# A change to a kernel

A Trainium2 kernel in raw Bass. Each change is traced through the code before it is run; then its result is given, and at the end why.

## The inputs

From the reference program:

~~~python
kernel_name = 'mk_cond_resid_d4_seqx_r4_44df15'
~~~

The reference program's inputs, by name, type and shape:

~~~text
x: float32 [8, 512, 256]
cond_1024: float32 [8, 256]
L0_cond_Wx: float32 [256, 256]
L0_cond_Wh: float32 [256, 256]
L0_cond_b: float32 [256]
L1_cond_Wx: float32 [256, 1024]
L1_cond_Wh: float32 [256, 1024]
L1_cond_b: float32 [1024]
L2_cond_w_q: float32 [256, 256]
L2_cond_b_q: float32 [256]
L2_cond_w_k: float32 [256, 256]
L2_cond_b_k: float32 [256]
L2_cond_w_v: float32 [256, 256]
L2_cond_b_v: float32 [256]
L2_cond_w_o: float32 [256, 256]
L2_cond_b_o: float32 [256]
L2_cond_w_f1: float32 [256, 1024]
L2_cond_b_f1: float32 [1024]
L2_cond_w_f2: float32 [1024, 256]
L2_cond_b_f2: float32 [256]
L2_cond_w_ada: float32 [256, 1536]
L2_cond_b_ada: float32 [1536]
L3_cond_gate_w: float32 [768, 4]
L3_cond_gate_b: float32 [4]
L3_cond_time_w: float32 [256, 8]
L3_cond_time_b: float32 [8]
L3_cond_ew1: float32 [4, 256, 1024]
L3_cond_eb1: float32 [4, 1024]
L3_cond_ew2: float32 [4, 1024, 256]
L3_cond_eb2: float32 [4, 256]
L3_cond_sw1: float32 [256, 1024]
L3_cond_sb1: float32 [1024]
L3_cond_sw2: float32 [1024, 256]
L3_cond_sb2: float32 [256]
~~~

## The kernel

This version passes the check below. Parts that the changes do not touch are left out, as marked.

~~~python
import itertools
import math
from contextlib import ExitStack
import numpy as np
import concourse.bass as bass
from concourse import mybir
fp32 = mybir.dt.float32
fp16 = mybir.dt.float16
bf16 = mybir.dt.bfloat16
u32 = mybir.dt.uint32
ALU = mybir.AluOpType
ACT = mybir.ActivationFunctionType
AX = mybir.AxisListType
P = 128
NB, T, D = 8, 512, 256
KC = D // P
CH = 16
NCH = T // CH
H, HD = 16, 16
FF = 1024
FC = FF // P
E, TOPK = 4, 2
NQ = T // P
EPS = 1e-7
MAXT = float(np.float32(1.0 - 1e-5))
ATMAX = math.atanh(MAXT)
# ... lines 27 to 31 left out
STEPS = (1 + TOPK) * FC
LEAD, HIDDEN, IN_NEXT = 3, 5, STEPS - 3
SPLIT_ACT, SPLIT_B = [(0, 0), (0, 2), (1, 0)], [(0, 1), (0, 3), (1, 1), (1, 2), (1, 3)]
class Signal:
    def __init__(self, nc, ctx, name, per=1):
        self.sem, self.per = ctx.enter_context(nc.semaphore(name)), per
    def at(self, round_, n=None):
        return self.sem, round_ * self.per + (self.per if n is None else n)
class Chain:
    def __init__(self, nc, ctx, name):
        self.sem, self.n = ctx.enter_context(nc.semaphore(name)), 0
    def link(self, ins):
        ins.then_inc(self.sem, 1)
        self.n += 1
        return ins
class Recurrence:
# ... lines 48 to 52 left out
    def __init__(self, nc, ctx, mem):
        sb = lambda n, s, d=fp32: mem.enter_context(nc.sbuf_tensor(n, s, d))
        self.banks = []
        def ps(n, w):
            self.banks.append(mem.enter_context(nc.psum_tensor(n, [P, 512], fp32))[:, :])
            return self.banks[-1][:, 0:w]
        self.XX = [sb(f"XX_{c}", [P, KC, CH * 2 * NB]) for c in range(3)]
        self.x1, self.x2 = ([sb(f"{n}_{par}", [P, KC, CH * NB]) for par in range(2)] for n in ("x1c", "x2c"))
        self.wx, self.wh = sb("wx", [P, KC, 4, D + D // 4]), sb("wh", [P, KC, 4, D + D // 4])
        self.bias = sb("bias", [P, D + D // 4])
# ... lines 63 to 70 left out
        self.sem = {n: ctx.enter_context(nc.semaphore(n)) for n in self.SIGNALS}
def recurrences(nc, R, F, Q, A, W):
    sem, LAG, SLOTS, PIECES = R.sem, R.LAG, R.SLOTS, T // 4
# ... lines 74 to 121 left out
                pe.wait_ge(sem["x1"], q + 1)
# ... lines 123 to 216 left out
                    dve.tensor_tensor(by_step(piece_of(R.x1, q)), halves(inputs(4 * q, 4))[:, :, :, 0, :], four_slots(4 * q, 0), ALU.add).then_inc(sem["x1"], 1)
# ... lines 218 to 250 left out
            act.dma_start(R.bias[:, O_R], A["bias"][:, O_R]).then_inc(sem["ld_bias"], 16)
# ... lines 252 to 269 left out
            act.dma_start(R.bias[:, 0:192], A["bias"][:, 0:192]).then_inc(sem["ld_bias"], 16)
# ... lines 271 to 353 left out
            F.stored(sp)
class Weights:
    def __init__(self, nc, ctx, A):
# ... lines 357 to 363 stand in the diff
            self.loads += self.pieces(self.of[name], A[name], shape)
        for name, width in (("bo", D), ("bf2", D), ("sb2", D)):
            self.of[name] = sb("W_" + name, [P, width])
# ... lines 367 to 372 left out
        self.vt = sb("vt", [P, NQ, H, 2 * HD])
        self.ones, self.half, self.mhalf = sb("ones_", [P, P]), sb("half", [P, 3 * H]), sb("mhalf", [P, NQ])
    @staticmethod
    def pieces(dst, src, shape):
        if len(shape) == 2 or shape[2] <= D:
            rows = 1 if shape[-1] == D else shape[1]
            return [(dst[:, k:k + rows], src[:, k:k + rows]) for k in range(0, shape[1], rows)]
        return [(dst[:, k, c:c + D], src[:, k, c:c + D]) for k in range(shape[1]) for c in range(0, shape[2], D)]
class AttentionInputs:
# ... lines 382 to 386 left out
    def __init__(self, nc, ctx, mem, A, W, x_dram, qkv_dram, ada_dram, mod_dram, last_rows):
        sb = lambda n, s: mem.enter_context(nc.sbuf_tensor(n, s, fp32))
        self.A, self.W = A, W
# ... lines 390 to 394 left out
        self.rows = sb("rows", [P, 2, D])
        self.x, self.z, self.zT = [sb(f"xr_{i}", [P, D + 1]) for i in range(2)], sb("zr", [P, D]), sb("zrT", [P, KC, P])
        self.zT_last, self.zT_first, self.s1_first = sb("zrT_last", [P, KC, P]), sb("zrT_first", [P, KC, P]), sb("s1_first", [P, 1])
        self.dump, self.qkv = sb("dumpr", [P, D]), sb("qkvr", [P, 3 * D])
        self.st6, self.mv, self.S = sb("st6r", [P, 6]), sb("mvr", [P, 2]), sb("Sr", [P, 16])
        self.minus, self.root = sb("minus", [P, 1]), sb("root", [P, 1])
        self.psA, self.psB = (mem.enter_context(nc.psum_tensor(n, [P, 512], fp32)) for n in ("psA", "psB"))
# ... lines 402 to 408 left out
    def at(self, name, chunk, n=None):
        return self.sig[name].at(chunk, n)
# ... lines 411 to 421 left out
    def load_conditioning(self, sp, j):
        cols = slice(2 * j * D, 2 * (j + 1) * D)
        for k in range(KC):
            sp.dma_start(self.wada[:, k, cols], self.A["w_ada"][:, k, cols]).then_inc(self.wada_in, 16)
    def load_products(self, sp, n):
        cols = slice(n * D, (n + 1) * D)
# ... lines 428 to 449 left out
        at = (c - self.GATHERED) * CH
# ... lines 451 to 499 left out
        at = (c - self.GATHERED) * CH
# ... lines 501 to 518 left out
        C = self.vector
# ... lines 520 to 535 left out
        C, c = self.vector, NCH - 1
# ... lines 537 to 566 left out
    def row_factors(self, dve, c):
        C, nz, s1 = self.vector, self.S[:, 8:9], self.S[:, 11:12] if c == NCH - 1 else self.S[:, 13:14]
# ... lines 569 to 575 left out
        made = dve.scalar_tensor_tensor(s1, nz, ATMAX, s1, ALU.min, ALU.mult)
# ... lines 577 to 580 left out
    def last_outputs(self, dve, which, n, banks, tile):
        c, cols = NCH - 2 + which, slice(n * D, (n + 1) * D)
# ... lines 583 to 597 left out
    def last_biased(self, pool, n, scaled):
        cols = slice(n * D, (n + 1) * D)
# ... lines 600 to 675 left out
    def vector_engine(self, dve):
        C = self.vector
        m, d, k, small, e, s1 = (self.S[:, i:i + 1] for i in (1, 5, 6, 9, 10, 13))
        def slot(i):
# ... lines 680 to 687 left out
            if i in (15, 19, 23):
                j = (i - 15) // 4
                dve.wait_ge(self.ada_ps, j + 1)
                bank, cols = (self.psB, self.psA)[j % 2], slice(j * 512, (j + 1) * 512)
# ... lines 692 to 699 left out
            for c, o in self.chunks(i):
# ... lines 701 to 717 left out
                if o in (23, 27, 31):
# ... lines 719 to 724 left out
                    cols = slice(third * D, (third + 1) * D)
                    self.raise_(dve.scalar_tensor_tensor(self.qkv[:, cols], self.psB[:, 0:D], s1, self.bqkv[:, cols], ALU.mult, ALU.add), "qkv_out")
        return slot
    def gpsimd_engine(self, pool, Q):
        W, C, S = self.W, self.gpsimd, self.S
        n, m, a, t, y, d, k, rn, nz, rstd, zz = (S[:, i:i + 1] for i in (0, 1, 2, 3, 4, 5, 6, 7, 8, 14, 15))
        half, mhalf = W.half[:, 0:1], W.mhalf[:, 0:1]
        def link(ins):
            C.link(ins)
            pool.wait_ge(C.sem, C.n)
        both = lambda out, x, z, op: link(pool.tensor_tensor(out, x, z, op))
        scaled = lambda out, x, c0, c1: link(pool.tensor_scalar(out, x, c0, c1, ALU.mult, ALU.add))
# ... lines 737 to 789 left out
class FirstHeads:
# ... lines 791 to 795 left out
        self.M, self.F, self.banks = M, F, banks
        self.scratch = mem.enter_context(nc.sbuf_tensor("squares", [P, 3 * D], fp32))
        self.sem = {n: ctx.enter_context(nc.semaphore("q_" + n)) for n in self.SIGNALS}
# ... lines 799 to 801 left out
    def at(self, name, q, back=0):
        if name in self.MADE_BY_VECTOR:
            return self.sem["vector"], 19 * q + self.MADE_BY_VECTOR[name] - back + (4 if q == NQ - 1 else 0)
        return self.sem["scalar"], 7 * q + self.MADE_BY_SCALAR[name] - back + ((2 if name == "sq" else 4) if q == NQ - 1 else 0)
# ... lines 806 to 811 left out
        q, last = divmod(c, 8)
# ... lines 813 to 823 left out
    def high(self, act, q, j):
        a, half = divmod(j, 2)
        heads = slice(half * H // 2, (half + 1) * H // 2)
# ... lines 827 to 835 left out
    def scalar_end(self, act, scaled):
        q, S = NQ - 1, self.M.S
# ... lines 838 to 857 left out
    def factors(self, dve, q, step):
# ... lines 859 to 861 left out
        made = self.at("tot", q)[1] + (0, 2, 4, 6, 7, 8)[step]
# ... lines 863 to 882 left out
    def scaled(self, dve, q, a):
        dve.wait_ge(*self.at("head_f", q))
        hf = self.hs[:, 1, q, a * H:(a + 1) * H].unsqueeze(2).to_broadcast([P, H, HD])
        dve.tensor_tensor(self.qkv[:, q, a], self.qkv[:, q, a], hf, ALU.mult).then_inc(self.sem["vector"], 1)
    def low(self, dve, q, j):
        a, half = divmod(j, 2)
        heads = slice(half * H // 2, (half + 1) * H // 2)
        dst = self.spl[:, a, q, heads].rearrange("p h (s t) d -> p h s t d", t=2)
        hi, lo = [(dst[:, :, 0, :, :], dst[:, :, 1, :, :]), (dst[:, :, :, 0, :], dst[:, :, :, 1, :])][a]
# ... lines 892 to 927 left out
    def bank(self, n):
        return self.banks[n % 4].bitcast(fp16)
    def transposes(self, pe, lo, hi):
        if lo == 0:
            pe.wait_ge(*self.at("lo", NQ - 2))
        for n in range(lo, hi):
            a, hp2 = self.parts[n]
# ... lines 935 to 941 left out
    def kept_busy(self, pe, n):
        for _ in range(n):
            pe.matmul(self.F.psA[:, :], self.F.wqkv[:, 0, 0:P], self.F.wqkv[:, 1, 0:512], start=True, stop=True)
# ... lines 945 to 956 left out
    def moved(self, copy, engine, n, raises):
        a, hp2 = self.parts[n]
        early = slice(0, (NQ - 1) * P)
        engine.wait_ge(self.sem["tr"], n + 1)
        copy(self.M.splT[:, a, 2 * hp2:2 * hp2 + 2, early], self.bank(n).rearrange("p (j t) -> p j t", j=2)[:, :, early]).then_inc(self.sem[raises], 1)
    def last_moved(self, copy, engine, a, raises):
        engine.wait_ge(self.sem["tr"], 8 + a + 1)
        copy(self.M.splT[:, a, :, (NQ - 1) * P:], self.bank(a).rearrange("p (h t) -> p h t", t=P)).then_inc(self.sem[raises], 1)
class Norm:
    def __init__(self, rows, mv, st6, squares):
        self.mv, self.st6, self.squares = mv, st6, squares
        self.X2, self.s1, self.n_, self.m_, self.t0, self.t1, self.al = (rows[:, i, :] for i in range(7))
class Stage:
# ... lines 970 to 984 stand in the diff
        self.nc, self.W, self.modrow, self.gateb = nc, W.of, W.modrow, W.gateb
        self.vt, self.ones, self.half, self.mhalf, self.I16 = W.vt, W.ones, W.half, W.mhalf, W.I16
        self.exp_scratch = sb("exp_scratch", [P, 1])
        self.big = sb("big", [P, NQ * 3 * D])
        self.qkv = self.big[:, :].rearrange("p (q a h d) -> p q a h d", q=NQ, a=3, h=H)
        self.spl, self.splT = sb("spl", [P, 2, NQ, H, 4, HD], fp16), sb("splT", [P, 2, H // 2, T], fp16)
        self.last_rows = self.spl[:, 0].rearrange("p q h s d -> p (q h s d)").bitcast(fp32)[:, 0:3 * D]
        self.acc, self.S = sb("acc", [P, 8, NQ]), sb("S", [P, 25, NQ])
# ... lines 993 to 995 left out
    def place(self, nc, mem):
        sb = lambda n, s, d=fp32: mem.enter_context(nc.sbuf_tensor(n, s, d))
        self.PS = [mem.enter_context(nc.psum_tensor(f"bank{i}", [P, 2, 512], fp32)) for i in range(4)]
        self.ada25 = sb("ada25", [P, 4, D])
        self.ew1, self.ew2 = [sb(f"ew1_{i}", [P, KC, FF]) for i in range(TOPK)], [sb(f"ew2_{i}", [P, FC, D]) for i in range(TOPK)]
        self.x3, self.x3T = sb("x3", [P, NQ, D]), sb("x3T", [P, KC, T])
        self.hidden = sb("hidden", [P, HIDDEN, T])
        self.weighted = sb("weighted", [P, NQ, D])
        self.eb2, self.eb1 = [sb(f"eb2_{i}", [P, D]) for i in range(TOPK)], sb("eb1s", [P, TOPK, FC])
        self.rows = [sb(f"x_{par}", [P, NQ, D + 1]) for par in range(2)]
        self.x, self.X2 = [t[:, :, 0:D] for t in self.rows], [t[:, :, D] for t in self.rows]
# ... lines 1007 to 1018 stand in the diff
        self.wm = sb("wm", [P, TOPK, NQ])
    def of_heads(self, name, batch, n=None):
        return self.sig[name].at(batch - 1, n)
    def bank(self, i):
        return self.PS[i // 2][:, i % 2, :]
    def sem(self, name):
        return self.sig[name].sem
# ... lines 1026 to 1033 left out
def tensor_round(pe, M, b, front, experts):
    e, bank, W, I = b - 1, M.bank, M.W, M.W["I"]
    at = lambda name, round_, n=None: M.sig[name].at(round_, n)
    def up(i):
        n, m = divmod(i, FC)
        if i == 0:
            pe.wait_ge(*at("x3T_hi", e))
            pe.wait_ge(*at("x3T_lo", e))
        if i < 2 and front:
            pe.wait_ge(*at("oT", b, i + 3))
        if i >= 2:
            pe.wait_ge(*at("hidden", e, i - 1))
        if n and m == 0:
            pe.wait_ge(*at(f"ew_in_{n - 1}", e))
        for k in range(KC):
            last = pe.matmul(bank(4 + i % 2), M.expert(n)[0][:, k, m * P:(m + 1) * P], M.x3T[:, k, :], start=k == 0, stop=k == KC - 1)
        last.then_inc(M.sem("eup"), 1)
    def down(i, e=e):
        n, m = divmod(i, FC)
        pe.wait_ge(*at("hidden", e, i + 1))
# ... lines 1054 to 1063 left out
        last.then_inc(M.sem("edown"), 1)
    def last_downs():
        for q in range(NQ):
            for i in (STEPS - 2, STEPS - 1):
                if q == 0:
                    pe.wait_ge(*at("hidden", e, i + 1))
                last = pe.matmul(M.last_bank(q), M.hidden[:, i % HIDDEN, q * P:(q + 1) * P], M.expert(TOPK)[1][:, i % FC, :], start=False, stop=i == STEPS - 1, skip_group_check=True)
            last.then_inc(M.sem("edown"), 1)
    last_three = [(i, q) for i in range(IN_NEXT, STEPS) for q in range(NQ)]
    def down_of_last(parts):
        for i, q in parts:
            n, m = divmod(i, FC)
            if q == 0:
                pe.wait_ge(*at("hidden", e - 1, i + 1))
            last = pe.matmul(M.y_bank(q), M.hidden[:, i % HIDDEN, q * P:(q + 1) * P], M.expert(n)[1][:, m, :], start=False, stop=m == FC - 1, skip_group_check=True)
            if q == NQ - 1:
                last.then_inc(M.sem("edown"), 1)
# ... lines 1081 to 1087 left out
    def transposes(src, banks, done, made, round_):
        for q in range(NQ):
            pe.wait_ge(*at(made, round_, q + 1))
            for k in range(KC):
                last = pe.transpose(bank(banks[k])[:, q * P:(q + 1) * P], src[:, q, k * P:(k + 1) * P], I[:, :])
                if q == NQ - 1:
# ... lines 1094 to 1100 stand in the diff
            last = pe.transpose(bank(k)[:, q * P:(q + 1) * P], M.z[:, q, k * P:(k + 1) * P], I[:, :])
        last.then_inc(M.sem("tT_ps"), 1)
    def gate_logits(bk):
# ... lines 1104 to 1107 left out
        last.then_inc(M.sem("logits"), 1)
    def gate_factors(bk):
        pe.wait_ge(*at("g6", e))
        pe.matmul(bank(bk)[:, 0:3 * TOPK], M.ones[0:1, :], M.g6[:, :], start=True, stop=True).then_inc(M.sem("b6_ps"), 1)
# ... lines 1112 to 1119 stand in the diff
                if q == 0 and a == 1:
                    pe.wait_ge(*M.of_heads("splT_A" if hp2 in (0, 2) else "splT_B", batch, hp2 // 2 + 1))
                for j in range(2):
# ... lines 1123 to 1127 left out
    def scores(n):
        g, kc = units[n]
        for pr in range(2):
            if n:
                pe.wait_ge(*at("exps", b, 2 * (n - 1) + pr + 1))
            elif pr == 0 and b:
                pe.wait_ge(*M.of_heads("splT_B", b))
                pe.wait_ge(*M.of_heads("splT_A", b))
            for j in range(2):
                hp, rows = 2 * g + pr, slice(64 * j, 64 * j + 64)
                last = pe.matmul(bank(2 * pr + j), M.splT[rows, 1, hp, kc * P:(kc + 1) * P], M.splT[rows, 0, hp, :], start=True, stop=True)
            last.then_inc(M.sem("scores"), 1)
    def values(n):
        g, kc = units[n]
        pe.wait_ge(*at("exps", b, 2 * n + 2))
        if n == 0:
            if b:
                pe.wait_ge(*M.of_heads("vt", b))
            if experts:
                pe.wait_ge(*at("x3T_lo", e))
                pe.wait_ge(*at("x3T_hi", e))
# ... lines 1149 to 1164 left out
    if experts and e:
        pe.wait_ge(*at("hidden", e - 1))
        transposes(M.x1, (4, 5), "x3T_ps", "x_out", e)
    if front:
# ... lines 1169 to 1171 left out
        for n, (g, kc) in enumerate(units):
# ... lines 1173 to 1183 left out
                gate_factors(7)
            values(n)
            if kc in (1, 2) and g > 0:
# ... lines 1187 to 1192 stand in the diff
            down(0)
            up(3)
        output_transposes(1)
        if experts:
            up(4)
        pe.wait_ge(*at("tT_lo", b))
        pe.wait_ge(*at("tT_hi", b))
# ... lines 1200 to 1202 left out
        last.then_inc(M.sem("wo_ps"), 1)
        if experts:
            down(1)
# ... lines 1206 to 1213 stand in the diff
            kept_busy(1)
        transposes(M.z, (0, 1), "zsT_ps", "zs", b)
        if experts:
            down(FC + 2)
    else:
# ... lines 1219 to 1225 left out
        for i in range(IN_NEXT, STEPS - 2):
            down(i)
        last_downs()
# ... lines 1229 to 1257 stand in the diff
            split_transposes(0, b + 1)
        if experts:
            steps(STEPS - 3, STEPS - 1)
        if b + 1 < NB:
            split_transposes(1, b + 1)
        if not experts:
            pe.wait_ge(*at("pq", b, 2))
# ... lines 1265 to 1267 left out
def vector_round(dve, M, b, front, experts):
    e, bank, S, acc, hs, W, z = b - 1, M.bank, M.S, M.acc, M.hs, M.W, M.z
    at = lambda name, round_, n=None: M.sig[name].at(round_, n)
    f3 = lambda t: t.rearrange("p a b -> p (a b)")
    C, Gc = M.chain, M.gate_chain
    up = lambda ins, name: ins.then_inc(M.sem(name), 1)
# ... lines 1274 to 1279 left out
    def gate_input():
        for n, (lo, hi) in enumerate(SEGS):
            if n == 0:
                dve.wait_ge(*at("x3T_lo", e))
                dve.wait_ge(*at("x3T_hi", e))
# ... lines 1285 to 1294 left out
    def gate_logits(bk):
        dve.wait_ge(*at("logits", e))
# ... lines 1297 to 1303 left out
        up(dve.tensor_reduce(G(1, 1), G(0, E), AX.X, ALU.max, negate=True), "l_max")
# ... lines 1305 to 1352 left out
    def last_outputs(e):
        dve.wait_ge(*at("y", e))
        last = e == NB - 1
        for q in range(NQ):
            if last or q == 0:
                dve.wait_ge(*at("edown", e, STEPS - 1 + q if last else None))
# ... lines 1359 to 1373 left out
    def log_norm(N, batch):
        dve.wait_ge(*at("pow2", batch, 1))
# ... lines 1376 to 1383 left out
        up(dve.scalar_tensor_tensor(N.t0, N.m_, 1.0, N.t1, ALU.add, ALU.mult), "ratio2")
# ... lines 1385 to 1398 left out
    def normalise(N, za, shift, batch):
        dve.wait_ge(*at("pow2", batch, 2))
# ... lines 1401 to 1403 left out
            up(dve.scalar_tensor_tensor(za[:, q, :], za[:, q, :], N.t1[:, q:q + 1], shift, ALU.mult, ALU.add), "z2")
    def norm_ratio(N, batch):
# ... lines 1406 to 1414 stand in the diff
        for q in range(NQ):
            dve.wait_ge(*at("w", b, NQ * nth + q + 1))
            if q:
                dve.wait_ge(C.sem, C.n)
            C.link(dve.tensor_tensor_reduce(out=M.dump_dve[:, :], in0=xa[:, q, :], in1=M.w[:, q, :], scale=1.0, scalar=0.0,
                                            op0=ALU.mult, op1=ALU.add, accum_out=acc[:, 3, q:q + 1]))
    def mobius_factors(X2, nth):
        na, ca, t0, n2, th, be, XY, Y2, den, pp, rr, t1 = (S[:, i, :] for i in (8, 9, 10, 11, 12, 13, 14, 15, 16, 17, 18, 19))
        norms = S[:, 23:25, :]
        dve.wait_ge(*at("pow_m", b, nth + 1))
# ... lines 1425 to 1429 left out
        up(dve.tensor_scalar(n2, n2, EPS, None, ALU.max), "n2")
        dve.wait_ge(*at("n2", b, nth + 1))
# ... lines 1432 to 1434 left out
        dve.wait_ge(*at("tanh", b, nth + 1))
# ... lines 1436 to 1453 left out
        up(dve.tensor_tensor(pp, pp, t0, ALU.mult), "pq")
# ... lines 1455 to 1464 left out
    def head_sums(batch, q):
        dve.wait_ge(*M.of_heads("qkv_sq", batch, q + 1))
        ins = dve.tensor_reduce(hs[:, 0, q, :], M.hsq[:, q * 768:(q + 1) * 768].rearrange("p (h d) -> p h d", d=HD), AX.X, ALU.add)
        up(ins, "hss") if q == NQ - 1 else C.link(ins)
    hf, h4 = hs[:, 1], lambda t: t.rearrange("p q (a h) -> p q a h", h=H)
    def head_totals(batch):
        dve.wait_ge(C.sem, C.n)
        dve.wait_ge(*M.of_heads("hss", batch))
        up(dve.tensor_reduce(acc[:, 4:7, :].rearrange("p a q -> p q a"), h4(hs[:, 0]), AX.X, ALU.add), "ss_h")
    def head_factors(batch):
        ht, tn, tr = hs[:, 2], S[:, 20:23, :].rearrange("p a q -> p q a"), hs[:, 3, :, 0:3]
        dve.wait_ge(*M.of_heads("pow_h", batch))
        C.link(dve.tensor_scalar(tn, tn, EPS, None, ALU.max))
        dve.wait_ge(C.sem, C.n)
        C.link(dve.reciprocal(tr, tn))
        dve.wait_ge(C.sem, C.n)
        C.link(dve.tensor_scalar(tn, tn, ATMAX, TO_HEADS, ALU.min, ALU.mult))
        dve.wait_ge(C.sem, C.n)
        C.link(dve.tensor_tensor(tn, tn, tr, ALU.mult))
        csb = tn.unsqueeze(3).to_broadcast([P, NQ, 3, H])
        dve.wait_ge(C.sem, C.n)
        dve.wait_ge(*M.of_heads("h_sqrt", batch))
        C.link(dve.tensor_tensor(h4(ht), h4(ht), csb, ALU.mult))
        dve.wait_ge(C.sem, C.n)
        C.link(dve.tensor_scalar(f3(ht), f3(ht), EPS, None, ALU.max))
        dve.wait_ge(C.sem, C.n)
        C.link(dve.reciprocal(f3(hf), f3(ht)))
        dve.wait_ge(C.sem, C.n)
        C.link(dve.scalar_tensor_tensor(f3(hf), f3(ht), ATMAX, f3(hf), ALU.min, ALU.mult))
        dve.wait_ge(C.sem, C.n)
        up(dve.tensor_tensor(h4(hf), h4(hf), csb, ALU.mult), "head_f")
    def scaled(batch, q):
        dve.wait_ge(*M.of_heads("head_f", batch))
        for a in (0, 1):
            up(dve.tensor_tensor(M.qkv[:, q, a], M.qkv[:, q, a], h4(hf)[:, q, a, :].unsqueeze(2).to_broadcast([P, H, HD]), ALU.mult), "qk")
    def low_parts(batch, q):
        for a in (0, 1):
            dst = M.spl[:, a, q].rearrange("p h (s t) d -> p h s t d", t=2)
            hi = [dst[:, :, 0, :, :], dst[:, :, :, 0, :]][a]
            lo = [dst[:, :, 1, :, :], dst[:, :, :, 1, :]][a]
            dve.wait_ge(*M.of_heads("hi", batch, 2 * q + a + 1))
            up(dve.tensor_tensor(lo, M.qkv[:, q, a].unsqueeze(2).to_broadcast([P, H, 2, HD]), hi, ALU.subtract), "lo")
    def splT_moved(batch, a, hp2):
        dve.wait_ge(*M.of_heads("splT_ps", batch, 4 * a + hp2 + 1))
        up(dve.tensor_copy(M.splT[:, a, 2 * hp2:2 * hp2 + 2, :].rearrange("p j t -> p (j t)"), bank(hp2).bitcast(fp16)), "splT_B")
# ... lines 1510 to 1551 left out
    if experts:
        dve.wait_ge(*at("x3T_ps", e, 2))
        up(dve.tensor_copy(M.x3T[:, 1, :], bank(5)), "x3T_hi")
# ... lines 1555 to 1566 left out
    if front:
# ... lines 1568 to 1591 left out
        up(dve.tensor_copy(M.zT[:, 1, :], bank(1)), "tT_hi")
        dve.wait_ge(*at("pow_o", b))
        C.link(dve.tensor_scalar(S[:, 8, :], S[:, 8, :], EPS, None, ALU.max))
        C.link(clipped_ratio(S[:, 7, :], S[:, 8, :], S[:, 9, :], C))
        dve.wait_ge(*at("wo_ps", b))
# ... lines 1597 to 1603 stand in the diff
        dve.wait_ge(C.sem, C.n)
        statistics(N, M.x1, range(NQ))
        moments(N)
        centred(N, M.x1, z, M.ada25[:, 2, :], (0, 1))
        log_norm(N, b)
        normalise(N, z, M.ada25[:, 1, :], b)
        norm_ratio(N, b)
# ... lines 1611 to 1657 stand in the diff
    e, bank, S, acc, hs, W, z = b - 1, M.bank, M.S, M.acc, M.hs, M.W, M.z
    at = lambda name, round_, n=None: M.sig[name].at(round_, n)
    up = lambda ins, name: ins.then_inc(M.sem(name), 1)
    f3 = lambda t: t.rearrange("p a b -> p (a b)")
    def hidden(*chunks):
        if not experts:
            return
        for i in chunks:
            n, m = divmod(i, FC)
            act.wait_ge(*at("eup", e, i + 1))
            if i >= HIDDEN:
                act.wait_ge(*at("edown", e, i - HIDDEN + 1))
# ... lines 1670 to 1672 left out
    def outputs(n):
        if not experts:
            return
        act.wait_ge(*at("edown", e, (n + 1) * FC))
# ... lines 1677 to 1684 left out
    def heads_squared(batch, q):
        if q == 0:
            act.wait_ge(*M.of_heads("qkv_in", batch))
        up(act.activation(M.hsq[:, q * 768:(q + 1) * 768], M.qkv[:, q].rearrange("p a h d -> p (a h d)"), ACT.Square), "qkv_sq")
    def head_roots(batch):
        act.wait_ge(*M.of_heads("hss", batch))
        up(act.activation(f3(hs[:, 2]), f3(hs[:, 0]), ACT.Sqrt), "h_sqrt")
    def high_parts(batch, q):
        for a in (0, 1):
            dst = M.spl[:, a, q].rearrange("p h (s t) d -> p h s t d", t=2)
            hi = [dst[:, :, 0, :, :], dst[:, :, :, 0, :]][a]
            act.wait_ge(*M.of_heads("qk", batch, 2 * q + a + 1))
            up(act.copy(hi, M.qkv[:, q, a].unsqueeze(2).to_broadcast([P, H, 2, HD])), "hi")
    def mobius_squares(nth, between):
        for q in range(NQ):
            act.wait_ge(*at("a", b, NQ * nth + q + 1))
            squares(z, acc[:, 1, :], 0, q, "a_sq" if q == NQ - 1 else None)
        between()
        for q in range(NQ):
            act.wait_ge(*at("w", b, NQ * nth + q + 1))
            squares(M.w, acc[:, 2, :], 4, q, "w_sq" if q == NQ - 1 else None)
    def mobius_scaled(xa, nth):
        act.wait_ge(*at("pq", b, nth + 1))
        for q in range(NQ):
            up(act.activation(z[:, q, :], xa[:, q, :], ACT.Identity, scale=S[:, 17, q:q + 1]), "xp")
    def tanh(nth):
        act.wait_ge(*at("n2", b, nth + 1))
        up(act.activation(S[:, 12, :], S[:, 11, :], ACT.Tanh), "tanh")
    def logarithm(N, batch):
        act.wait_ge(*at("ratio2", batch))
        up(act.activation(N.t1, N.t0, ACT.Ln), "log2")
    def norm_squares(N, za, batch):
        for q in range(NQ):
            act.wait_ge(*at("z2", batch, q + 1))
# ... lines 1719 to 1727 stand in the diff
    if front and b:
        act.activation(M.exp_scratch[:, :], M.mhalf[:, 0:1], ACT.Exp)
    if experts and e:
        x3T_moved()
    if front:
        for n in range(H // 4 * NQ):
# ... lines 1734 to 1740 left out
            if n == 6 and experts:
                act.wait_ge(*at("l_max", e))
                up(act.activation(M.gr[:, 16:16 + E], M.gr[:, 0:E], ACT.Exp, bias=M.gr[:, 8:9]), "l_exp")
        hidden(0)
# ... lines 1745 to 1756 stand in the diff
        hidden(11, 12)
# ... lines 1758 to 1800 stand in the diff
        hidden(0, 1)
        act.wait_ge(*at("l_max", e))
        up(act.activation(M.gr[:, 16:16 + E], M.gr[:, 0:E], ACT.Exp, bias=M.gr[:, 8:9]), "l_exp")
# ... lines 1804 to 1808 left out
def gpsimd_round(pool, M, b, front, experts):
    e, S, acc = b - 1, M.S, M.acc
    at = lambda name, round_, n=None: M.sig[name].at(round_, n)
# ... lines 1812 to 1830 left out
    def mobius_power(nth):
        pool.wait_ge(*at("w_sq", b, nth + 1))
        power(S[:, 23:25, :], acc[:, 1:3, :], two_roots, at("a_sq", b, nth + 1), "pow_m")
    def head_values(batch):
        power(S[:, 20:23, :].rearrange("p a q -> p q a"), acc[:, 4:7, :].rearrange("p a q -> p q a"),
              M.half[:, 0:3 * NQ].rearrange("p (q a) -> p q a", a=3), M.of_heads("ss_h", batch), "pow_h")
        hf4 = M.hs[:, 1].rearrange("p q (a h) -> p q a h", h=H)
# ... lines 1838 to 1843 stand in the diff
        power(S[:, 8, :], acc[:, 7, :], root, at("ss_t", b), "pow_o")
        mobius_power(0)
        norm_powers(M.norm2, b, 1)
# ... lines 1847 to 1855 left out
def sync_round(sp, M, A, b, front, experts, x_dram, qkv_dram, ada_dram, out):
    e = b - 1
    at = lambda name, round_, n=None: M.sig[name].at(round_, n)
    rows = lambda batch, lo, hi: ada_dram[batch:batch + 1, lo * D:hi * D].rearrange("o n -> (o n)").partition_broadcast(P)
# ... lines 1860 to 1863 left out
    if b + 1 < NB and b:
        sp.wait_ge(*M.of_heads("lo", b))
        sp.wait_ge(*M.of_heads("vt", b))
    if b + 1 < NB:
        load_qkv(b + 1)
    if front:
        if b:
            sp.wait_ge(*at("w", b - 1))
        sp.dma_start(flat(M.ada25[:, :, :]), rows(b, 2, 6)).then_inc(M.sem("ada25_in"), 16)
        if b:
            sp.wait_ge(*at("x_out", b - 1))
        sp.dma_start(M.rows[b % 2][:, :, :], tokens(x_dram, b)).then_inc(M.sem("x_in"), 16)
# ... lines 1876 to 1892 left out
def program(nc, A, out):
    with ExitStack() as ctx:
# ... lines 1895 to 1897 left out
        W = Weights(nc, ctx, A)
        M = Stage(nc, ctx, W)
# ... lines 1900 to 1931 left out
def kernel(**inputs):
# ... lines 1933 to 1936 left out
    L2 = lambda n: f["L2_cond_" + n]
# ... lines 1938 to 1941 left out
    rows = lambda a: a.reshape(-1, P, a.shape[-1]).transpose(1, 0, 2)
    cols = lambda a: a.reshape(-1, P).T
    token = np.arange(T).reshape(NQ, P).T
    arrays = {
# ... lines 1946 to 1949 left out
        "bias": np.repeat(np.concatenate([figo(f["L1_cond_b"]), f["L0_cond_b"].reshape(4, D // 4)], axis=1), 32, axis=0),
        "I": np.eye(P, dtype=np.float32),
# ... lines 1952 to 1959 stand in the diff
        "eb2": L3("eb2"),
        "sw1": rows(L3("sw1")), "sb1": cols(L3("sb1")), "sw2": rows(L3("sw2")), "sb2": L3("sb2"),
# ... lines 1962 to 1969 left out
~~~

## The check

Each version is built for the chip and then run in the instruction-level simulator with its race detector on. The run must end, and the outputs must be finite and agree with the reference within bounds. A version can fail by a data race, a semaphore race, a deadlock, NaN or inf, wrong values, a read of memory that it has not written, or a refusal by the build. The simulator fills memory that was never written with NaN and refuses most reads of bytes that still belong to an earlier tile.

## Change 1, to the kernel above

~~~diff
--- before.py
+++ after.py
@@ -357,7 +357,7 @@
         sb = lambda n, s, d=fp32: ctx.enter_context(nc.sbuf_tensor(n, s, d))
         self.loads, self.loaded = [], ctx.enter_context(nc.semaphore("weights_loaded"))
         self.of = {}
-        for name, shape in (("wo", [P, KC, D]), ("wf1", [P, KC, FF]), ("wf2", [P, FC, D]),
+        for name, shape in (("wo", [P, KC, D]), ("wf", [P, FC, 2 * D]),
                             ("sw1", [P, KC, FF]), ("sw2", [P, FC, D]), ("gate_w", [P, 3 * KC, E]),
                             ("bf1", [P, FC]), ("sb1", [P, FC]), ("segs", [P, 3, NQ])):
             self.of[name] = sb("W_" + name, shape)
@@ -970,15 +970,15 @@
     SIGNALS = {
         "ada25_in": 16, "x_in": 16, "qkv_in": 16, "eb_in": 64, "ew_in_0": 32, "ew_in_1": 32, "out": 16,
         "splT_ps": 8, "scores": 32, "av": 16, "O_ps": 4, "tT_ps": KC, "wo_ps": 1,
-        "zsT_ps": KC, "u_ps": FC, "ff_ps": 1, "utot_ps": 1, "x3T_ps": KC, "logits": 1, "b6_ps": 1, "eup": STEPS, "edown": STEPS,
+        "zsT_ps": KC, "gram_ps": 4, "ff_ps": NQ, "x3T_ps": KC, "logits": 1, "b6_ps": 1, "eup": STEPS, "edown": STEPS,
         "log2": 1, "squares2": 1, "a_sq": 2, "w_sq": 2, "qkv_sq": NQ, "h_sqrt": 1,
-        "hi": 2 * NQ, "splT_A": 3, "exps": 32, "tT_lo": 1, "tanh": 2, "xp": 2 * NQ, "zsT_lo": 1, "u": FC, "u_sq": FC, "x3T_lo": 1,
+        "hi": 2 * NQ, "splT_A": 3, "exps": 32, "tT_lo": 1, "tanh": 2, "xp": 2 * NQ, "zsT_lo": 1, "gram": 5, "x3T_lo": 1,
         "l_exp": 1, "hidden": STEPS, "y_act": 2 * NQ,
         "ss2": 2, "hss": 1, "ss_h": 1, "ss_o": 4, "ss_t": 1, "ss_f": 1, "ratio2": 1, "z2": NQ,
         "head_f": 1, "qk": 2 * NQ, "lo": 2 * NQ, "splT_B": 5, "oT": 4, "O": 4,
-        "o_t": 4, "tT_hi": 1, "a": 2 * NQ, "w": 2 * NQ, "n2": 2, "pq": 2, "zs": NQ, "zsT_hi": 1, "u_ss": FC - 1, "x_out": NQ, "x3T_hi": 1,
+        "o_t": 4, "tT_hi": 1, "a": 2 * NQ, "w": 2 * NQ, "n2": 2, "pq": 2, "zs": NQ, "zsT_hi": 1, "ff_bias": NQ, "x_out": NQ, "x3T_hi": 1,
         "x3_moved": 1, "gate_in": 1, "l_max": 1, "idx": 1, "g6": 1, "b6": 1, "x3_bias": NQ, "x3_out": NQ,
-        "pow2": 3, "pow_h": 1, "root_o": 4, "pow_o": 1, "pow_f": 1, "pow_m": 2, "vt": NQ, "y": 2 * NQ,
+        "pow2": 3, "pow_h": 1, "root_o": 4, "pow_o": 1, "pow_f": 1, "pow_m": 2, "vt": NQ, "y": 2 * NQ, "wide": 1,
     }
     def __init__(self, nc, ctx, W):
         sb = lambda n, s, d=fp32: ctx.enter_context(nc.sbuf_tensor(n, s, d))
@@ -1007,12 +1007,12 @@
         self.x1, self.z, self.w = sb("x1", [P, NQ, D]), sb("z", [P, NQ, D]), sb("w_", [P, NQ, D])
         self.zT = sb("zT", [P, KC, T])
         self.pexp = sb("pexp", [P, 2, 4, 512])
-        self.uT = self.pexp[:, :, :, :].rearrange("p a b c -> p (a b) c")
+        self.gram, self.ff_rows, self.bias_square = sb("gram", [P, KC, 2 * D]), sb("ff_rows", [P, 2 * D]), sb("bias_square", [P, 1])
+        self.bias_wide = self.hidden[:, 0:2, :].rearrange("p a (m w) -> p (a m) w", w=P)
         halves = [self.spl[:, a].rearrange("p q h s d -> p (q h s d)").bitcast(fp32) for a in range(2)]
         self.oT, self.O = halves[0].rearrange("p (g t) -> p g t", g=H // 4), halves[1].rearrange("p (q h d) -> p q h d", q=NQ, h=H)
         self.hsq = self.spl[:, :, :, :, :, :].rearrange("p a q h s d -> p (a q h s d)").bitcast(fp32)
-        self.dump, self.dump_dve, self.uss = sb("dump", [P, 8, D]), sb("dump_dve", [P, D]), sb("uss", [P, T])[:, :]
-        self.usq = self.splT[:, :, :, :].rearrange("p a h t -> p (a h t)").bitcast(fp32).rearrange("p (m t) -> p m t", m=FC)
+        self.dump, self.dump_dve = self.pexp[:, 0, :, :].rearrange("p j (h d) -> p (j h) d", d=D), sb("dump_dve", [P, D])
         self.norm2 = Norm(self.S, sb("mv2", [P, NQ, 2]), sb("st62", [P, NQ, 6]), self.acc[:, 0, :])
         self.gin, self.gi, self.gr = sb("gin", [P, 3, KC]), sb("gi", [P, 3, KC]), sb("gr", [1, 64])
         self.gidx, self.g6, self.b6 = sb("gidx", [1, 8], u32), sb("g6", [1, 3 * TOPK]), sb("b6", [P, 3 * TOPK])
@@ -1094,7 +1094,19 @@
                     last.then_inc(M.sem(done), 1)
     def kept_busy(n):
         for _ in range(n):
-            pe.matmul(bank(4), W["wf1"][:, 0, 0:P], W["wf1"][:, 1, 0:T], start=True, stop=True)
+            pe.matmul(bank(4), W["wf"][:, 0, 0:P], W["wf"][:, 1, :], start=True, stop=True)
+    def gram(k):
+        for m in range(FC):
+            last = pe.matmul(bank(4 + k), W["wf"][:, m, D + k * P:D + (k + 1) * P], W["wf"][:, m, :], start=m == 0, stop=m == FC - 1)
+        last.then_inc(M.sem("gram_ps"), 1)
+    def gram_of_bias():
+        pe.wait_ge(*at("wide", b))
+        for m in range(FC):
+            last = pe.matmul(bank(6), M.bias_wide[:, m, :], W["wf"][:, m, :], start=m == 0, stop=m == FC - 1)
+        last.then_inc(M.sem("gram_ps"), 1)
+        for m in range(FC):
+            last = pe.matmul(bank(7)[:, 0:1], M.bias_wide[:, m, :], W["bf1"][:, m:m + 1], start=m == 0, stop=m == FC - 1)
+        last.then_inc(M.sem("gram_ps"), 1)
     def output_transposes(k):
         pe.wait_ge(*at("o_t", b, 2 * (k + 1)))
         for q in range(NQ):
@@ -1112,8 +1124,8 @@
     def split_transposes(a, batch):
         for hp2 in range(H // 4):
             v16 = bank(hp2).bitcast(fp16)
-            if a == 0 and hp2 in (0, 2):
-                pe.wait_ge(*at("a" if hp2 else "ss_f", batch - 1))
+            if a == 0:
+                pe.wait_ge(*at("ff_bias", batch - 1, hp2 + 1))
             for q in range(NQ):
                 if hp2 == 0:
                     pe.wait_ge(*M.of_heads("lo", batch, 2 * q + a + 1))
@@ -1187,6 +1199,8 @@
                 back(g - 1, range(2 * kc - 2, 2 * kc))
         output_transposes(0)
         back(H // 4 - 1)
+        if not experts:
+            gram(0)
         if experts:
             up(1)
             up(2)
@@ -1206,8 +1220,9 @@
             steps(LEAD + 2, FC + LEAD + 2)
             up(FC + LEAD + 2)
         if not experts:
-            pe.wait_ge(*at("ratio2", b))
-            kept_busy(2)
+            gram(1)
+            gram_of_bias()
+            pe.wait_ge(*at("gram", b))
             pe.wait_ge(*at("z2", b, 1))
             kept_busy(2)
             pe.wait_ge(*at("squares2", b))
@@ -1229,29 +1244,13 @@
     if front:
         pe.wait_ge(*at("zsT_lo", b))
         pe.wait_ge(*at("zsT_hi", b))
-        def second(m):
-            pe.wait_ge(*at("u", b, m + 1))
-            for q in range(NQ):
-                last = pe.matmul(bank(2 + q // 2)[:, (q % 2) * D:(q % 2 + 1) * D], M.uT[:, m, q * P:(q + 1) * P], W["wf2"][:, m, :],
-                                 start=(m == 0 and q % 2 == 0), stop=m == FC - 1, skip_group_check=True)
-            return last
-        for m in range(FC):
-            if m >= 2:
-                pe.wait_ge(*at("u", b, m - 1))
+        for q in range(NQ):
             for k in range(KC):
-                last = pe.matmul(bank(m % 2), W["wf1"][:, k, m * P:(m + 1) * P], M.zT[:, k, :], start=k == 0, stop=k == KC - 1)
-            last.then_inc(M.sem("u_ps"), 1)
-            if m:
-                second(m - 1)
+                last = pe.matmul(bank(q), M.zT[:, k, q * P:(q + 1) * P], M.gram[:, k, :], start=k == 0, stop=k == KC - 1)
+            last.then_inc(M.sem("ff_ps"), 1)
         if experts:
             up(FC + LEAD + 3)
-        second(FC - 1).then_inc(M.sem("ff_ps"), 1)
-        if experts:
             down(FC + 3)
-        pe.wait_ge(*at("u_ss", b))
-        for q in range(NQ):
-            last = pe.matmul(bank(0)[:, q:q + 1], M.uss[:, q * P:(q + 1) * P], M.ones[:, 0:1], start=q == 0, stop=True, skip_group_check=True)
-        last.then_inc(M.sem("utot_ps"), 1)
         if experts:
             steps(FC + LEAD + 4, STEPS - 3)
         if b + 1 < NB:
@@ -1406,9 +1405,9 @@
         dve.wait_ge(*at("pow2", batch, 3))
         C.link(dve.tensor_scalar(N.n_, N.n_, EPS, None, ALU.max))
         C.link(clipped_ratio(N.s1, N.n_, N.t0, C))
-    def mobius_products(banks, bias, gate, xa, nth):
-        for q in range(NQ):
-            up(dve.scalar_tensor_tensor(z[:, q, :], bank(banks[q // 2])[:, (q % 2) * D:(q % 2 + 1) * D], S[:, 7, q:q + 1], bias[:, :], ALU.mult, ALU.add), "a")
+    def mobius_products(made, bias, gate, xa, nth):
+        for q in range(NQ):
+            up(dve.scalar_tensor_tensor(z[:, q, :], made(q), S[:, 7, q:q + 1], bias[:, :], ALU.mult, ALU.add), "a")
         for q in range(NQ):
             dve.wait_ge(*at("a", b, NQ * nth + q + 1))
             up(dve.tensor_tensor(M.w[:, q, :], z[:, q, :], gate, ALU.mult), "w")
@@ -1597,7 +1596,7 @@
         dve.wait_ge(*at("ada25_in", b))
         dve.wait_ge(*at("x_in", b))
         dve.wait_ge(C.sem, C.n)
-        mobius_products((2, 3), W["bo"], M.ada25[:, 0, :], M.x[b % 2], 0)
+        mobius_products(lambda q: bank(2 + q // 2)[:, (q % 2) * D:(q % 2 + 1) * D], W["bo"], M.ada25[:, 0, :], M.x[b % 2], 0)
         mobius_factors(M.X2[b % 2], 0)
         mobius_sum(0)
         N = M.norm2
@@ -1611,47 +1610,58 @@
         dve.wait_ge(C.sem, C.n)
         for q in range(NQ):
             up(dve.tensor_scalar(z[:, q, :], z[:, q, :], N.s1[:, q:q + 1], None, ALU.mult), "zs")
+        if not experts:
+            dve.wait_ge(*at("gram", b))
+        for q in range(NQ):
+            dve.wait_ge(*at("zs", b, q + 1))
+            if q:
+                dve.wait_ge(C.sem, C.n)
+            C.link(dve.tensor_tensor_reduce(out=M.dump_dve[:, :], in0=z[:, q, :], in1=M.ff_rows[:, D:], scale=1.0, scalar=M.bias_square[:, :],
+                                            op0=ALU.mult, op1=ALU.add, accum_out=S[:, 9, q:q + 1]))
         dve.wait_ge(*at("zsT_ps", b, 2))
         up(dve.tensor_copy(M.zT[:, 1, :], bank(1)), "zsT_hi")
     if front:
         heads = b + 1 < NB
+        def linear_outputs(q):
+            dve.wait_ge(*at("ff_ps", b, q + 1))
+            dve.wait_ge(C.sem, C.n)
+            C.link(dve.tensor_tensor_reduce(out=M.dump_dve[:, :], in0=z[:, q, :], in1=bank(q)[:, D:], scale=1.0, scalar=S[:, 9, q:q + 1],
+                                            op0=ALU.mult, op1=ALU.add, accum_out=acc[:, 7, q:q + 1]))
+            up(dve.tensor_tensor(M.w[:, q, :], bank(q)[:, 0:D], M.ff_rows[:, 0:D], ALU.add), "ff_bias")
         if heads:
             head_sums(b + 1, 0)
             head_sums(b + 1, 1)
-        for m in range(1, FC):
-            dve.wait_ge(*at("u_sq", b, m + 1))
-            if m > 1:
-                dve.wait_ge(*at("u_ss", b, m - 1))
-            up(dve.tensor_tensor(M.uss, M.usq[:, 0, :] if m == 1 else M.uss, M.usq[:, m, :], ALU.add), "u_ss")
-            if heads and m == 1:
-                head_sums(b + 1, 2)
-                head_sums(b + 1, 3)
-                head_totals(b + 1)
-            if heads and m == 3:
-                head_factors(b + 1)
-            if heads and m >= 4:
-                scaled(b + 1, m - 4)
-            if heads and m >= 5:
-                low_parts(b + 1, m - 5)
-        if heads and experts:
-            low_parts(b + 1, NQ - 1)
-        dve.wait_ge(*at("utot_ps", b))
-        up(dve.tensor_copy(acc[:, 7, :], bank(0)[:, 0:NQ]), "ss_f")
-        if heads and not experts:
-            low_parts(b + 1, NQ - 1)
+        linear_outputs(0)
+        linear_outputs(1)
+        if heads:
+            head_sums(b + 1, 2)
+            head_sums(b + 1, 3)
+            head_totals(b + 1)
+        linear_outputs(2)
+        linear_outputs(3)
+        dve.wait_ge(C.sem, C.n)
+        up(dve.tensor_scalar(acc[:, 7, :], acc[:, 7, :], 0.0, None, ALU.max), "ss_f")
+        if heads:
+            head_factors(b + 1)
         dve.wait_ge(*at("pow_f", b))
         C.link(dve.tensor_scalar(S[:, 8, :], S[:, 8, :], EPS, None, ALU.max))
         C.link(clipped_ratio(S[:, 7, :], S[:, 8, :], S[:, 9, :], C))
-        dve.wait_ge(*at("ff_ps", b))
-        dve.wait_ge(C.sem, C.n)
-        mobius_products((2, 3), W["bf2"], M.ada25[:, 3, :], M.x1, 1)
+        dve.wait_ge(*at("ff_bias", b))
+        dve.wait_ge(C.sem, C.n)
+        mobius_products(lambda q: M.w[:, q, :], W["bf2"], M.ada25[:, 3, :], M.x1, 1)
+        if heads:
+            for q in range(NQ):
+                scaled(b + 1, q)
         mobius_factors(M.norm2.X2, 1)
+        if heads:
+            for q in range(NQ):
+                low_parts(b + 1, q)
         mobius_sum(1)
         for q in range(NQ):
             if q == 0:
                 dve.wait_ge(C.sem, C.n)
             up(dve.tensor_tensor(M.x1[:, q, :], M.x1[:, q, :], M.x[b % 2][:, q, :], ALU.add), "x_out")
-        if heads and experts:
+        if heads:
             for a, hp2 in SPLIT_B:
                 splT_moved(b + 1, a, hp2)
 def scalar_round(act, M, b, front, experts):
@@ -1719,9 +1729,17 @@
             squares(za, N.squares, 0, q, "squares2" if q == NQ - 1 else None)
     def splT_moved(batch, *groups):
         for a, hp2 in groups:
-            if batch == 1 or (a, hp2) not in SPLIT_B:
+            if (a, hp2) not in SPLIT_B:
                 act.wait_ge(*M.of_heads("splT_ps", batch, 4 * a + hp2 + 1))
                 up(act.copy(M.splT[:, a, 2 * hp2:2 * hp2 + 2, :].rearrange("p j t -> p (j t)"), bank(hp2).bitcast(fp16)), "splT_B" if (a, hp2) in SPLIT_B else "splT_A")
+    def gram_moved(k):
+        act.wait_ge(*at("gram_ps", b, k + 1))
+        up(act.copy(M.gram[:, k, :], bank(4 + k)), "gram")
+    def bias_rows_moved():
+        act.wait_ge(*at("gram_ps", b, 4))
+        up(act.copy(M.ff_rows[:, 0:D], bank(6)[:, 0:D]), "gram")
+        up(act.activation(M.ff_rows[:, D:], bank(6)[:, D:], ACT.Identity, scale=2.0), "gram")
+        up(act.copy(M.bias_square[:, :], bank(7)[:, 0:1]), "gram")
     def x3T_moved():
         act.wait_ge(*at("x3T_ps", e, 1))
         up(act.copy(M.x3T[:, 0, :], bank(4)), "x3T_lo")
@@ -1745,12 +1763,18 @@
         act.wait_ge(*at("tT_ps", b, 1))
         up(act.copy(M.zT[:, 0, :], bank(0)), "tT_lo")
         hidden(1, 2, 3, 4)
+        if not experts:
+            gram_moved(0)
         mobius_squares(0, lambda: None)
         hidden(5, 6)
         tanh(0)
+        if not experts:
+            gram_moved(1)
         mobius_scaled(M.x[b % 2], 0)
         hidden(7, 8)
         logarithm(M.norm2, b)
+        if not experts:
+            bias_rows_moved()
         hidden(9, 10)
         norm_squares(M.norm2, z, b)
         outputs(0)
@@ -1758,43 +1782,27 @@
         act.wait_ge(*at("zsT_ps", b, 1))
         up(act.copy(M.zT[:, 0, :], bank(0)), "zsT_lo")
         hidden(13)
-        for m in range(FC):
-            act.wait_ge(*at("u_ps", b, m + 1))
-            up(act.activation(M.uT[:, m, :], bank(m % 2), ACT.Identity, bias=W["bf1"][:, m:m + 1]), "u")
-            act.wait_ge(*at("u", b, m + 1))
-            up(act.activation(M.usq[:, m, :], M.uT[:, m, :], ACT.Square), "u_sq")
-            if b + 1 < NB:
-                if m < 2:
-                    heads_squared(b + 1, 2 * m)
-                    heads_squared(b + 1, 2 * m + 1)
-                if m == 2:
-                    head_roots(b + 1)
-                    act.activation(M.exp_scratch[:, :], M.mhalf[:, 0:1], ACT.Gelu_apprx_tanh)
-                if m >= 5:
-                    high_parts(b + 1, m - 5)
         if b + 1 < NB:
-            high_parts(b + 1, NQ - 1)
+            for q in range(NQ):
+                heads_squared(b + 1, q)
+            head_roots(b + 1)
+            act.activation(M.exp_scratch[:, :], M.mhalf[:, 0:1], ACT.Gelu_apprx_tanh)
         hidden(14)
-        if not experts:
-            splT_moved(1, (0, 0))
         mobius_squares(1, lambda: hidden(15))
-        if not experts:
-            splT_moved(1, (0, 1), (0, 2), (0, 3))
+        if b + 1 < NB:
+            for q in range(NQ):
+                high_parts(b + 1, q)
         hidden(16)
         tanh(1)
-        if not experts:
-            splT_moved(1, (1, 0), (1, 1))
         hidden(17)
         mobius_scaled(M.x1, 1)
-        if not experts:
-            splT_moved(1, (1, 2), (1, 3))
         hidden(18)
         outputs(1)
         hidden(19, 20)
-        if experts and b + 1 < NB:
+        if b + 1 < NB:
             splT_moved(b + 1, (0, 0), (0, 2))
         hidden(21, 22)
-        if experts and b + 1 < NB:
+        if b + 1 < NB:
             splT_moved(b + 1, (1, 0))
         hidden(23)
     else:
@@ -1838,6 +1846,8 @@
         pool.wait_ge(*M.of_heads("head_f", batch))
         for q in range(NQ):
             pool.tensor_tensor(M.vt[:, q, :, 0:HD], M.qkv[:, q, 2], hf4[:, q, 2, :].unsqueeze(2).to_broadcast([P, H, HD]), ALU.mult).then_inc(M.sem("vt"), 1)
+    if front and not experts:
+        pool.tensor_copy(M.bias_wide, M.W["bf1"][:, :].unsqueeze(2).to_broadcast([P, FC, P])).then_inc(M.sem("wide"), 1)
     if front:
         for g in range(H // 4):
             power(M.hs[:, 2, :, 4 * g:4 * g + 4], M.hs[:, 0, :, 4 * g:4 * g + 4], M.half[:, 0:4 * NQ].rearrange("p (q h) -> p q h", h=4), at("ss_o", b, g + 1), "root_o")
@@ -1952,8 +1962,8 @@
         "segs": np.stack([(token >= lo) & (token < hi) for lo, hi in SEGS], axis=1).astype(np.float32),
         "wqkv": rows(np.concatenate([L2("w_q"), L2("w_k"), L2("w_v")], axis=1)),
         "bqkv": np.concatenate([L2("b_q"), L2("b_k"), L2("b_v")]),
-        "wo": rows(L2("w_o")), "bo": L2("b_o"), "wf1": rows(L2("w_f1")), "bf1": cols(L2("b_f1")),
-        "wf2": rows(L2("w_f2")), "bf2": L2("b_f2"), "w_ada": rows(L2("w_ada")), "b_ada": L2("b_ada"),
+        "wo": rows(L2("w_o")), "bo": L2("b_o"), "wf": np.concatenate([rows(L2("w_f2")), rows(L2("w_f1").T)], axis=-1), "bf1": cols(L2("b_f1")),
+        "bf2": L2("b_f2"), "w_ada": rows(L2("w_ada")), "b_ada": L2("b_ada"),
         "gate_w": rows(L3("gate_w")), "gate_b": L3("gate_b")[None, :], "time_w": rows(L3("time_w")), "time_b": L3("time_b"),
         "ew1": np.stack([rows(L3("ew1")[e]) for e in range(E)]), "ew2": np.stack([rows(L3("ew2")[e]) for e in range(E)]),
         "eb1": np.stack([cols(L3("eb1")[e]) for e in range(E)], axis=1), "eb1d": np.stack([cols(L3("eb1")[e]) for e in range(E)]),
~~~

### Trace

1. Hunks in order.
   - Weights: `wf1`, `wf2` become `wf` [P, FC, 2D].
   - SIGNALS: u-signals and `utot_ps` go. `gram_ps` 4, `ff_ps` 4, `gram` 5, `ff_bias` 4 and `wide` 1 come.
   - Buffers: `gram`, `ff_rows`, `bias_square` are new. `bias_wide` views `hidden[:, 0:2]`, `dump` views `pexp[:, 0]`; `uT`, `uss`, `usq` go.
   - Tensor: `gram(k)` into banks 4, 5; `gram_of_bias` into 6, 7; new waits in `split_transposes`; the feed-forward goes to banks 0 to 3.
   - Vector: `mobius_products` takes a function; the reduces into `S[:, 9]` and `linear_outputs` are new; head work is reordered.
   - Scalar: `gram_moved`, `bias_rows_moved`; head work is reordered; batch 1 no longer has its own splT split.
   - GpSimd: one broadcast copy. Arrays: `wf` is made on the host.

2. Algebra. The host lays `wf[:, m]` as rows m of [W2 | W1ᵀ]. `gram(k)` has stationary `wf[:, m, D+k*P:...]`, so bank 4+k holds rows k of [W1·W2 | W1·W1ᵀ] once m = 0..7 are summed. `bias_wide[:, m, :]` repeats b in every column, so each row of bank 6 is [b·W2 | b·W1ᵀ], and bank 7 column 0 is b·b. With `scale=2.0`, the squared norm is z·G·z + 2z·W1·b + b·b, and the output is z·W1·W2 + b·W2. Both equal the old u expressions. Rounding below zero is caught by `ALU.max` with 0.0.

3. Shapes. `hidden[:, 0:2, :]` is [P,2,512], regrouped to [P,8,128], which matches the broadcast of bf1. `pexp[:, 0]` is [P,4,512], regrouped to [P,8,256], the old dump shape. Each matmul output is at most 512 fp32, one bank. `pieces` gave 8+8 loads for wf1 and wf2; for `wf` it gives 8·2 = 16, so the list length is unchanged. SBUF: +4096 +2048 +one word, −8192 −2048, and the weights are equal, so the total shrinks.

4. Does bank 4 still hold attention data at `gram(0)`? It follows `back(H // 4 - 1)`. The line `pe.wait_ge(*at("oT", b, i + 3))` in `up` shows bank 4 is free at oT 3 and bank 5 at oT 4. The wait inside `back` is left out. In later rounds `up(1)` stands right after the same call with its own oT 4 wait. Round 0 depends on `back(3)` reading the fourth oT group through `M.oT`, which cannot be transposed before it is moved; that gives oT 4 before bank 4 is written.

5. Could `kept_busy`, writing bank 4, hit `gram_moved(0)`? Between `gram(0)` and `gram(1)` the printed calls are output transposes and the wo matmul. After `gram_of_bias` stands `pe.wait_ge(*at("gram", b))`, value 5. Increments: two from `gram_moved`, three from `bias_rows_moved`, total 5. `gram_ps`: 1+1+2 = 4. The fillers come only after all moves. Banks 6 and 7: the O groups were consumed before o_t reached 4, which `output_transposes(1)` awaits.

6. Round 0 cycle? PE issues gram(0), output_transposes(1), wo, gram(1), gram_of_bias (waits `wide`), then waits gram. Scalar does tT_lo, gram_moved(0), squares, tanh(0), gram_moved(1), xp, log, bias rows. None of these needs a later PE item. `wide` is issued on GpSimd before its power chain. Vector waits `gram` only after zs. No loop here.

7. `bias_wide` in `hidden`: the first hidden write is in round 1, after `eup`, which follows gram_of_bias in PE order, and matmuls complete in program order. GpSimd reading bf1 needs the weights loaded, and hidden's bytes need the recurrence finished. The round entry is left out, so nothing printed contradicts or shows either wait; this stays a residual risk.

8. `dump` inside `pexp`. The first dump write of a round follows `a`, hence `wo_ps`, hence every values matmul that read pexp. The next round's exps follow scores, which wait for splT_A, incremented by Scalar after its squares. ScalarE is strict FIFO, and nothing reads dump. That overlap is ordered.

9. Feed-forward banks. PE waits zsT_lo and zsT_hi, so banks 0 and 1 are copied; banks 2 and 3 were read for the first `a`, which precedes zs. `linear_outputs(q)` waits ff_ps q+1 and reads one PSUM operand per instruction. PE meanwhile writes another bank. `ff_bias` q+1 is raised by the last reader of bank q, and `split_transposes` waits exactly hp2+1 before writing bank hp2. Vector is FIFO, so the earlier reduce is over.

10. `M.w` as carrier: Scalar's first w squares ended before `pow_m`, which Vector waited for. `mobius_products` reads all four w rows after full `ff_bias`, then overwrites each after its `a` wait. `z` is overwritten after zsT_ps 2, so PE transposes are over. `S[:, 9]` is written by linked reduces and read after `C.sem` waits; `clipped_ratio` reuses it only after `ss_f`, whose own C wait covers them. `scalar=` now takes a [P,1] operand. The Trainium skill allows such operands on Vector in general; whether this builder call takes one is not shown.

11. GpSimd order: head_values (pow_h, wait head_f, vt), then pow_f. The passing Vector code awaited pow_h before raising ss_f, so GpSimd cannot have blocked on ss_f first. Now Vector raises ss_h, then ss_f, passes head_factors to head_f, then waits pow_f. Both orders advance.

12. Scalar against Vector: Scalar squares the heads, then waits hss, which follows `linear_outputs(1)` and needs only ff_ps 2. `mobius_squares(1)` waits a and w, raised before `scaled`. `high_parts` waits qk, raised before `mobius_factors`, whose tanh comes after. `low_parts` waits hi, already issued. High parts overwrite hsq only after the head sums, through qk.

13. Experts, middle trip: hidden(16) needs eup 17 and edown 12. PE does up(14), down(11), then steps from 15; up(16) needs hidden 15, i.e. index 14, issued before `mobius_squares(1)`. Up(20) needs index 18, issued after xp, with no PE dependency on split transposes. Hidden(21) follows the moves (0,0), (0,2), and split(0) precedes steps(21, 23). Batch 1 now moves like later batches: A counts 3, B counts 5. In the last front round, `heads` false skips all of it consistently.

14. Weighing: no fault found. The riskiest new access is GpSimd's copy into `hidden` from bf1. PE's read is closed by `pe.wait_ge(*at("wide", b))`, while its start rests on unseen entry waits. Next come the pointer `scalar=` and bank reuse, the latter closed by `ff_bias`. The forecast is a pass.

Verdict before the run: it passes the check (chance of passing: 80 in 100).

### Result

The version passed the check. It also gave the right result on a Trainium2 chip.

## Why change 1 passed

A near version deadlocked:

~~~text
DeadlockException: Deadlock detected!
simulate(): machine quiescent with 59 timeline(s) still parked — deadlock:
  core 0 I-39568: parked on SemWait { wait: SyncWait { sync_type: semaphore, id: 150, ant_name: Some("s_lo"), wait_mode: sem_ge_imm, wait_value: Some(1), wait_reg: None }, receive_overhead_ns: 29 }
  core 0 I-39590: pa
~~~

From that version to this one:

~~~diff
--- before.py
+++ after.py
@@ -1662,5 +1662,5 @@
                 dve.wait_ge(C.sem, C.n)
             up(dve.tensor_tensor(M.x1[:, q, :], M.x1[:, q, :], M.x[b % 2][:, q, :], ALU.add), "x_out")
-        if heads and experts:
+        if heads:
             for a, hp2 in SPLIT_B:
                 splT_moved(b + 1, a, hp2)
@@ -1730,5 +1730,5 @@
     def splT_moved(batch, *groups):
         for a, hp2 in groups:
-            if batch == 1 or (a, hp2) not in SPLIT_B:
+            if (a, hp2) not in SPLIT_B:
                 act.wait_ge(*M.of_heads("splT_ps", batch, 4 * a + hp2 + 1))
                 up(act.copy(M.splT[:, a, 2 * hp2:2 * hp2 + 2, :].rearrange("p j t -> p (j t)"), bank(hp2).bitcast(fp16)), "splT_B" if (a, hp2) in SPLIT_B else "splT_A")
@@ -1789,27 +1789,19 @@
             act.activation(M.exp_scratch[:, :], M.mhalf[:, 0:1], ACT.Gelu_apprx_tanh)
         hidden(14)
-        if not experts:
-            splT_moved(1, (0, 0))
         mobius_squares(1, lambda: hidden(15))
         if b + 1 < NB:
             for q in range(NQ):
                 high_parts(b + 1, q)
-        if not experts:
-            splT_moved(1, (0, 1), (0, 2), (0, 3))
         hidden(16)
         tanh(1)
-        if not experts:
-            splT_moved(1, (1, 0), (1, 1))
         hidden(17)
         mobius_scaled(M.x1, 1)
-        if not experts:
-            splT_moved(1, (1, 2), (1, 3))
         hidden(18)
         outputs(1)
         hidden(19, 20)
-        if experts and b + 1 < NB:
+        if b + 1 < NB:
             splT_moved(b + 1, (0, 0), (0, 2))
         hidden(21, 22)
-        if experts and b + 1 < NB:
+        if b + 1 < NB:
             splT_moved(b + 1, (1, 0))
         hidden(23)
~~~

The easiest place to break is Scalar's order in round 0. Batch 1's chain is `high_parts` raises `hi`, Vector's `low_parts` waits for it and raises `lo`, PE's `split_transposes` waits for `lo` and raises `splT_ps`, and `splT_moved` waits for that.

In this version `high_parts(b + 1, q)` stands before every move, and the first move, `splT_moved(b + 1, (0, 0), (0, 2))`, comes after `hidden(19, 20)`. Between them `tanh(1)` is issued too, so Vector can pass `mobius_factors` and reach `low_parts`.

The near version kept `splT_moved(1, (0, 0))` under `if not experts:`, before `mobius_squares(1, ...)` and `high_parts`. Scalar there waits for `splT_ps` 1, while the squares and `hi` that would lead to it stand behind that wait. Vector never raises `lo`. The message shows a wait on `s_lo` for 1, which equals `2 * q + a + 1` at q = 0, a = 0: likely PE in `split_transposes(0, 1)`. The rest of the message is cut off.

The five `SPLIT_B` groups moved to Vector, after `x_out`, behind `if heads:`, and Scalar's filter now drops them for batch 1 as well. The deciding rule comes from the code: a queue blocked at a wait cannot issue the later instruction that would satisfy it. The Trainium skill calls ScalarE's queue strict FIFO.

The trace in hindsight. The forecast was right. Step 12 covered part of it, by placing `high_parts` before `tanh(1)` and `low_parts` behind `hi`. Step 13 added the counts, A 3 and B 5, which recount correctly from `SPLIT_ACT` and `SPLIT_B`. The trace never followed the loop `splT_ps`, `lo`, `hi` for batch 1 in round 0, where the near version stopped, so that risk was closed only in part.



Steps 4, 5 and 7 rested on left-out lines: the wait inside `back`, the use of banks 6 and 7, and the round entry before the copy into `bias_wide`. The pass settles those for the simulator, and the separate chip run gave the right result. Step 10's doubt about a [P, 1] operand as `scalar=` is settled by the accepted build.

To carry over. When a change moves producing work such as `high_parts` later on an engine's queue, check every wait left ahead of it on that queue, the first-round special case included, and follow its semaphore through the other engines for a need of the moved work.
